# A change to a kernel

A Trainium2 kernel in raw Bass. Each change is traced through the code before it is run; then its result is given, and at the end why.

## The inputs

The reference program's inputs, by name, type and shape:

~~~text
L0_attn_seq: float32 [2, 1024, 128]
L0_attn_W_delta: float32 [128, 128]
L0_attn_b_delta: float32 [128]
L0_attn_W_value: float32 [128, 128]
L0_attn_b_value: float32 [128]
L0_ffn_weight: float32 [128, 128]
L0_ffn_alpha: float32 [1]
L0_ffn_bias: float32 [128]
L1_attn_W_Q: float32 [8, 128, 16]
L1_attn_W_K: float32 [8, 128, 16]
L1_attn_W_V: float32 [8, 128, 16]
L1_attn_W_G: float32 [128, 128]
L1_attn_W_O: float32 [128, 128]
L1_attn_gn_weight: float32 [128]
L1_attn_gn_bias: float32 [128]
L1_ffn_w_gate: float32 [128, 8]
L1_ffn_w_noise: float32 [128, 8]
L1_ffn_Wd: float32 [8, 128, 64]
L1_ffn_bd: float32 [8, 64]
L1_ffn_Wu: float32 [8, 64, 128]
L1_ffn_bu: float32 [8, 128]
~~~

## The kernel

This version passes the check below. Parts that the changes do not touch are left out, as marked.

~~~python
from contextlib import ExitStack
import numpy as np
import concourse.bass as bass
from concourse import mybir
F32 = mybir.dt.float32
F32R = mybir.dt.float32r
ALU = mybir.AluOpType
ACT = mybir.ActivationFunctionType
AX = mybir.AxisListType
P = 128
BATCH, SEQ, DIM = 2, 1024, 128
PAIRS = SEQ // P
HEADS, HEAD = 8, 16
CHUNK = 64
CHUNKS = P // CHUNK
STRIPES = 4
EXPERTS, NECK = 8, 64
DOWN = EXPERTS * NECK // P
EPS = 1e-5
LAG = 3
PEEL = 3
W_PARTS = [("delta", DIM), ("value", DIM), ("ffn", DIM), ("b_delta", 1), ("b_value", 1), ("b_ffn", 1),
           ("alpha", 1)]
V_PARTS = [("qk", 2 * DIM), ("v", DIM), ("g_logit", DIM + EXPERTS), ("o", DIM),
           ("down", EXPERTS * NECK), ("up", DOWN * DIM), ("b_down", DOWN), ("b_up", DIM),
           ("gn_w", DIM), ("gn_b", DIM)]
C_PARTS = [("identity", P), ("causal", CHUNK), ("same_head", DIM), ("even_head", 1), ("odd_head", 1),
           ("descending", BATCH * EXPERTS)]
def columns(parts):
    at, out = 0, {}
    for name, n in parts:
        out[name] = (at, at + n)
        at += n
    return out, at
W_AT, W_N = columns(W_PARTS)
V_AT, V_N = columns(V_PARTS)
C_AT, C_N = columns(C_PARTS)
def constants():
# ... lines 39 to 46 left out
    put("descending", np.tile(np.arange(EXPERTS, 0, -1), BATCH)[None, :])
# ... lines 48 to 61 left out
def two_layers(nc, x, w0, w1, const, tables, gate_rows, out):
    with ExitStack() as ctx:
        def sb(name, *shape):
            return ctx.enter_context(nc.sbuf_tensor(name, [P, *shape], F32))
        def sb_split(name, *shape):
            return [ctx.enter_context(nc.sbuf_tensor(name + part, [P, *shape], F32R)) for part in ("_high", "_low")]
        def sem(name):
            return ctx.enter_context(nc.semaphore(name))
# ... lines 70 to 76 left out
        W = {k: w0_sb[:, a:b] for k, (a, b) in W_AT.items()}
        V = {k: w1_sb[:, a:b] for k, (a, b) in V_AT.items()}
        C = {k: c_sb[:, a:b] for k, (a, b) in C_AT.items()}
# ... lines 80 to 146 left out
        state_b = sb("state_b", BATCH, DIM)
# ... lines 148 to 157 left out
        update = sb("update", BATCH, DIM)
        ps = ctx.enter_context(nc.psum_tensor("ps", [P, 8, 512], F32))
        bank_t = ps[:, 0, 0:256]
        bank_x = ps[:, 0, 256:512]
        bank_dv = ps[:, 1, :]
        bank_up = lambda p: bank_dv[:, 256:512] if isinstance(p, int) and p == PAIRS - 1 else bank_x
        bank_f = ps[:, 2, :]
        g_logits = bank_f[:, 0:BATCH * (DIM + EXPERTS)].rearrange("p (b n) -> p b n", b=BATCH)
# ... lines 166 to 171 left out
        names = """x_first x_next x_rest w0_in w1_in const_in tab_in ones_set zeros_set carry_set state_set v_split_set q_wide_set
# ... lines 173 to 178 left out
            gate_wide_in down_z0 down_z1 hidden_r0 hidden_r1 gated_h_r bias_z moe_z scores_z masked_r state_k0
            state_b_r state_k1 state_a_r y_z y_sq_r y_var_r y_vare_r y_rstd_r y_norm_r y_w_r
            gated_y_r gated_y_T gated_yT_r ret_z sig_moe_r moe_silu_r update_r out_r out_w""".split()
        S = {n: sem(n) for n in names}
        def live(p):
            return not isinstance(p, int) or 0 <= p < PAIRS
        def first(p):
            return isinstance(p, int) and p == 0
        def at_least(p, n):
            return not isinstance(p, int) or p >= n
        def through(p):
            return min(p + 1, PAIRS) if isinstance(p, int) else p + 1
        def all_steps(engine, step):
            for s in range(-1, PEEL):
                step(s)
            with engine.Fori(PEEL + 2, PAIRS + 1) as count:
                step(count - 2)
            for s in range(PAIRS - 1, PAIRS + LAG):
                step(s)
        def pair(buffer, b, p):
            return buffer[:, b, p, :] if isinstance(p, int) else buffer[:, b, bass.ds(p, 1), :]
        def both(buffer, p):
            return buffer[:, :, p, :] if isinstance(p, int) else buffer[:, :, bass.ds(p, 1), :]
        def spread(ap, n, m):
            return ap.rearrange("p (n o) -> p n o", o=1).to_broadcast([P, n, m])
        block = ctx.enter_context(nc.Block())
        @block.sync
        def _(sp):
# ... lines 207 to 215 left out
            def spread_gates(p):
                sp.wait_ge(S["gatesT_r"], p + 1)
                if not first(p):
                    sp.wait_ge(S["gate_wide_in"], p * 32)
                sp.dma_start(gate_rows, gatesT[0:EXPERTS, :]).then_inc(S["gate_rows_w"], 16)
                sp.wait_ge(S["gate_rows_w"], p * 16 + 16)
                if not first(p):
                    sp.wait_ge(S["gated_h_r"], p)
                rows = gate_rows.rearrange("(c h) t -> h c t", h=2)
                for h in range(2):
                    src = rows[h].rearrange("(o c) t -> o c t", o=1).to_broadcast([NECK, DOWN, BATCH * P])
                    sp.dma_start(gate_wide[NECK * h:NECK * (h + 1)], src).then_inc(S["gate_wide_in"], 16)
            def store(p):
                sp.wait_ge(S["out_r"], p + 1)
                o = out.rearrange("b (p t) d -> t b p d", t=P)
                for b in range(BATCH):
                    if isinstance(p, int):
                        dst = o[:, b, p, :]
                    else:
                        dst = o[:, b, bass.ds(p, 1), :]
                    sp.dma_start(dst, pair(out_sb, b, p)).then_inc(S["out_w"], 16)
            def step(s):
                if live(s - 2):
                    spread_gates(s - 2)
                if live(s - 3):
                    store(s - 3)
# ... lines 242 to 244 left out
        def _(pe):
            half = lambda b: slice(b * P, (b + 1) * P)
            def split_product(dst, left, right):
                pe.matmul(dst, left[0], right[1], start=True, stop=False)
                pe.matmul(dst, left[1], right[0], start=False, stop=False)
                return pe.matmul(dst, left[0], right[0], start=False, stop=True)
# ... lines 251 to 253 left out
            pe.wait_ge(S["const_in"], 16)
            def turn_y(p):
                pe.wait_ge(S["gated_y_r"], p + 1)
                if not (isinstance(p, int) and p == PAIRS - 1):
                    pe.wait_ge(S["moe_silu_r"], p + 1)
                for b in range(BATCH):
                    mm = pe.transpose(bank_t[:, half(b)], gated_y[:, b, :], C["identity"])
                mm.then_inc(S["gated_y_T"], 1)
            def turn_x(p):
                pe.wait_ge(S["xn0_r"], p + 1)
                if at_least(p, 2):
                    pe.wait_ge(S["xn1T_r"], p - 1)
                if at_least(p, 4):
                    pe.wait_ge(S["update_r"], p - 3)
                for b in range(BATCH):
                    mm = pe.transpose(bank_x[:, half(b)], xn0[:, b, :], C["identity"])
                mm.then_inc(S["xn0_T"], 1)
            def output(p):
                pe.wait_ge(S["gated_yT_r"], p + 1)
                for b in range(BATCH):
                    mm = pe.matmul(bank_t[:, half(b)], gated_yT[:, half(b)], V["o"], start=True, stop=True)
                mm.then_inc(S["ret_z"], 1)
            def project0(p):
                pe.wait_ge(S["xn0T_r"], p + 1)
                if first(p):
                    pe.wait_ge(S["w0_in"], 16)
                if not first(p):
                    pe.wait_ge(S["x1_r"], p)
                pe.matmul(bank_dv[:, 0:256], W["delta"], xn0T[:], start=True, stop=True)
                pe.matmul(bank_dv[:, 256:512], W["value"], xn0T[:], start=True, stop=True).then_inc(S["dv_z"], 1)
            def project_ffn(p):
                if first(p):
                    pe.wait_ge(S["tern_r"], 1)
                if at_least(p, 2):
                    pe.wait_ge(S["g_silu_r"], p - 1)
                    pe.wait_ge(S["logits_r"], p - 1)
                pe.matmul(bank_f[:, 0:256], w_tern[:], xn0T[:], start=True, stop=True).then_inc(S["ffn_z"], 1)
            def turn_gated0(p):
                pe.wait_ge(S["gated0_r"], p + 1)
                for b in range(BATCH):
                    mm = pe.transpose(bank_dv[:, half(b)], gated0[:, half(b)], C["identity"])
                mm.then_inc(S["gated0_T"], 1)
            def turn_x1(p):
                pe.wait_ge(S["xn1_r"], p + 1)
                pe.wait_ge(S["xn0T_r"], through(p + 1))
                if at_least(p, 3):
                    pe.wait_ge(S["update_r"], p - 2)
                for b in range(BATCH):
                    mm = pe.transpose(bank_t[:, half(b)], xn1[:, b, :], C["identity"])
                mm.then_inc(S["xn1_T"], 1)
            def project_qk(p):
                if first(p):
                    pe.wait_ge(S["w1_in"], 16)
                pe.wait_ge(S["xn1T_r"], p + 1)
                if not first(p):
                    pe.wait_ge(S["xn1T_low_r"], p)
                    pe.wait_ge(S["w1_high_r"], 3)
                    pe.wait_ge(S["w1_low_r"], 3)
                if not first(p):
                    pe.wait_ge(S["hidden_r1"], p)
                for b in range(BATCH):
                    dst = bank_qk[:, b * 256:b * 256 + 256]
                    if first(p):
                        mm = pe.matmul(dst, xn1T_first[:, half(b)], V["qk"], start=True, stop=True)
                    else:
                        mm = split_product(dst, [part[:, half(b)] for part in xn1T], [part[:] for part in w_qk])
                mm.then_inc(S["qk_z"], 1)
            def project_v(p):
                pe.wait_ge(S["xn1T_twice_r"], p + 1)
                if first(p):
                    pe.wait_ge(S["w_v_r"], 1)
                for b in range(BATCH):
                    for k in range(CHUNKS):
                        n = b * CHUNKS + k
                        mm = pe.matmul(bank_v[:, n * DIM:(n + 1) * DIM], xn1T_twice[:, n, :, :].rearrange("p h t -> p (h t)"),
                                       w_v[:], start=True, stop=True)
                mm.then_inc(S["v_z"], 1)
            def project_g(p):
                pe.wait_ge(S["ffn_silu_r"], through(p + 1))
                if not first(p):
                    pe.wait_ge(S["gatesT_r"], p)
                for b in range(BATCH):
                    if first(p):
                        mm = pe.matmul(g_logits[:, b, :], xn1T_first[:, half(b)], V["g_logit"],
                                       start=True, stop=True)
                    else:
                        mm = split_product(g_logits[:, b, :], [part[:, half(b)] for part in xn1T], [part[:] for part in w_g])
                mm.then_inc(S["g_z"], 1)
            def turn_qk(p):
                pe.wait_ge(S["qk_r"], p + 1)
                if not first(p):
                    pe.wait_ge(S["masked_r"], BATCH * p)
                for i in range(2):
                    for b in range(BATCH):
                        mm = pe.transpose(bank_qkT[:, (2 * i + b) * P:(2 * i + b + 1) * P], qk[:, b, i, :],
                                          C["identity"])
                mm.then_inc(S["qk_T"], 1)
            def experts_down(p):
                for c in range(DOWN):
                    if c == 2:
                        pe.wait_ge(S["v_split_r"], p + 1)
                    bank = (bank_qk, bank_v)[c // 2]
                    dst = bank[:, (c % 2) * 256:(c % 2) * 256 + 256]
                    if first(p):
                        mm = pe.matmul(dst, V["down"][:, c * P:(c + 1) * P], xn1T_first[:], start=True, stop=True)
                    else:
                        mm = split_product(dst, [part[:, c * P:(c + 1) * P] for part in w_down], [part[:] for part in xn1T])
                    if c % 2:
                        mm.then_inc(S[f"down_z{c // 2}"], 1)
            def turn_gates(p):
                pe.wait_ge(S["gates_r"], p + 1)
                pe.wait_ge(S["g_silu_r"], p + 1)
                pe.wait_ge(S["ffn_silu_r"], through(p + 2))
                for b in range(BATCH):
                    mm = pe.transpose(bank_f[0:EXPERTS, half(b)], gates[:, b, :], C["identity"])
                mm.then_inc(S["gates_T"], 1)
            def score(p, b):
                if b == 0:
                    pe.wait_ge(S["kT_r"], p + 1)
                    pe.wait_ge(S["q_wide_r"], p + 1)
                    pe.wait_ge(S["qT_r"], p + 1)
                elif not first(p):
                    pe.wait_ge(S["y_w_r"], p)
                for k in range(CHUNKS):
                    mm = pe.matmul(scores[:, b, k * 256:(k + 1) * 256], kT[:, b, k, :, :],
                                   q_wide[:, b, k, :, :].rearrange("p s i -> p (s i)"), start=True, stop=True)
                mm.then_inc(S["scores_z"], 1)
            def add_to_state(p, k):
                rows = slice(64 * k, 64 * k + 64)
                if k == 0:
                    pe.wait_ge(S["v_twice_r"], p + 1)
                    if first(p):
                        pe.wait_ge(S["state_set"], 1)
                        pe.wait_ge(S["zeros_set"], 1)
                        pe.matmul(bank_s, zeros[:, 0:P], zeros[:], start=True, stop=False, skip_group_check=True)
                    else:
                        pe.wait_ge(S["state_a_r"], p)
                else:
                    pe.wait_ge(S["state_b_r"], p + 1)
                for b in range(BATCH):
                    mm = pe.matmul(bank_s[:, b * DIM:(b + 1) * DIM], qk[rows, b, 1, :], v_twice[rows, b, k, :],
                                   start=False, stop=False, skip_group_check=True, tile_position=(64 * k, 0))
                mm.then_inc(S[f"state_k{k}"], 1)
            def read_out(p, k):
                if k == 0:
                    pe.wait_ge(S["masked_r"], BATCH * (p + 1))
                    pe.wait_ge(S["v_split_r"], p + 1)
                rows = slice(64 * k, 64 * k + 64)
                state = (state_a, state_b)[k]
                for b in range(BATCH):
                    at = b * P + k * CHUNK
                    pe.matmul(bank_y[rows, b * DIM:(b + 1) * DIM], qT[:, at:at + CHUNK], state[:, b, :],
                              start=True, stop=False, skip_group_check=True)
                    for i in range(STRIPES):
                        mm = pe.matmul(bank_y[rows, b * DIM + 32 * i:b * DIM + 32 * i + 32],
                                       masked[:, b, k, i, :], v_split[:, b, k, 32 * i:32 * i + 32],
                                       start=False, stop=(i == STRIPES - 1), skip_group_check=True)
                if k == CHUNKS - 1:
                    mm.then_inc(S["y_z"], 1)
            def experts_bias(p):
                pe.wait_ge(S["gatesT_r"], p + 1)
                pe.wait_ge(S["xn1T_r"], through(p + 2))
                pe.wait_ge(S["xn0T_r"], through(p + 3))
                if isinstance(p, int) and p > 0:
                    pe.wait_ge(S["update_r"], p)
                for b in range(BATCH):
                    mm = pe.matmul(bank_up(p)[:, half(b)], gatesT[0:EXPERTS, half(b)], V["b_up"][0:EXPERTS, :],
                                   start=(b == 0), stop=False, skip_group_check=True)
                mm.then_inc(S["bias_z"], 1)
            def experts_up(p):
                pe.wait_ge(S["gated_h_r"], p + 1)
                for b in range(BATCH):
                    for c in range(DOWN):
                        mm = pe.matmul(bank_up(p)[:, half(b)], gated_h[:, c, half(b)], V["up"][:, c * DIM:(c + 1) * DIM],
                                       start=False, stop=(c == DOWN - 1), skip_group_check=True)
                mm.then_inc(S["moe_z"], 1)
            def step(s):
                z, a, b, c, d = s + 1, s, s - 1, s - 2, s - 3
                if live(c):
                    score(c, 0)
                    score(c, 1)
                if live(d):
                    experts_bias(d)
                    if live(c) and not live(b):
                        turn_gates(c)
                    experts_up(d)
                    if not live(c):
                        turn_y(d)
                if live(c):
                    if live(b) or not live(d):
                        turn_gates(c)
                    add_to_state(c, 0)
                if live(b) and not live(c):
                    project_qk(b)
                    project_v(b)
                if live(z) and not live(b):
                    turn_x(z)
                if live(a):
                    turn_gated0(a)
                if live(c):
                    if live(b):
                        project_qk(b)
                    read_out(c, 0)
                    if live(d):
                        turn_y(d)
                    add_to_state(c, 1)
                    read_out(c, 1)
                if live(d):
                    output(d)
                if live(b):
                    if live(c):
                        project_v(b)
                    project_g(b)
                    if live(z):
                        turn_x(z)
                    turn_qk(b)
                    experts_down(b)
                if live(z):
                    project0(z)
                if live(a):
                    turn_x1(a)
                if live(z):
                    project_ffn(z)
            all_steps(pe, step)
        @block.scalar
        def _(act):
            act.dma_start(c_sb[:], const).then_inc(S["const_in"], 16)
            act.wait_ge(S["zeros_set"], 1)
            act.activation(table_load[:], zeros[:, 0:1], ACT.Sigmoid)
            def norm0_out(p):
                act.wait_ge(S["xn0_T"], p + 1)
                if not first(p):
                    act.wait_ge(S["ffn_z"], p)
                act.copy(xn0T[:], bank_x).then_inc(S["xn0T_r"], 1)
            def sigmoids0(p):
                if first(p):
                    act.wait_ge(S["w0_in"], 16)
                    act.wait_ge(S["neg_b_r"], 1)
                act.wait_ge(S["dv_z"], p + 1)
                if not first(p):
                    act.wait_ge(S["drive_r"], p)
                act.activation(delta[:], bank_dv[:, 0:256], ACT.Sigmoid, bias=W["b_delta"]).then_inc(S["delta_r"], 1)
                if not first(p):
                    act.wait_ge(S["scan_r"], 2 * p)
                act.activation(keep[:], bank_dv[:, 0:256], ACT.Sigmoid, bias=neg_b_delta[:], scale=-1.0).then_inc(S["keep_r"], 1)
                act.wait_ge(S["ffn_z"], p + 1)
                if not first(p):
                    act.wait_ge(S["ffn_silu_r"], p)
                act.activation(sig_ffn[:], bank_f[:, 0:256], ACT.Sigmoid, bias=W["b_ffn"]).then_inc(S["sig_ffn_r"], 1)
            def norm1_out(p):
                act.wait_ge(S["xn1_T"], p + 1)
                if not first(p):
                    act.wait_ge(S["down_z1"], p)
                chunks = bank_t.rearrange("p (n o t) -> p n o t", o=1, t=CHUNK).to_broadcast([P, BATCH * CHUNKS, 2, CHUNK])
                act.copy(xn1T_twice[:], chunks).then_inc(S["xn1T_twice_r"], 1)
                dst = xn1T_first if first(p) else xn1T[0]
                act.copy(dst[:], bank_t).then_inc(S["xn1T_r"], 1)
            def weights_high():
                act.wait_ge(S["w1_in"], 16)
                for name, w in (("qk", w_qk), ("g_logit", w_g), ("down", w_down)):
                    act.copy(w[0][:], V[name]).then_inc(S["w1_high_r"], 1)
            def v_out(p):
                act.wait_ge(S["v_z"], p + 1)
                if first(p):
                    act.wait_ge(S["v_split_set"], 1)
                else:
                    act.wait_ge(S["y_z"], p)
                act.copy(v_twice[:].rearrange("p b k d -> p (b k d)"), bank_v).then_inc(S["v_twice_r"], 1)
                for h in range(2):
                    rows = slice(64 * h, 64 * h + 64)
                    of_heads = lambda a: a.rearrange("p (s h d) -> p s h d", h=2, d=HEAD)[:, :, h, :]
                    ins = act.copy(of_heads(v_split[rows].rearrange("p b k d -> p (b k d)")), of_heads(bank_v[rows]))
                ins.then_inc(S["v_split_r"], 1)
            def gate_sigmoid(p):
                act.wait_ge(S["g_z"], p + 1)
                if not first(p):
                    act.wait_ge(S["g_silu_r"], p)
                act.activation(sig_g[:], g_logits[:, :, 0:DIM], ACT.Sigmoid).then_inc(S["sig_g_r"], 1)
            def shares(p):
                act.wait_ge(S["margin_r"], p + 1)
                if not first(p):
                    act.wait_ge(S["gates_r"], p)
                act.activation(share1[:], margin[:], ACT.Sigmoid).then_inc(S["share1_r"], 1)
                act.activation(share2[:], margin[:], ACT.Sigmoid, scale=-1.0).then_inc(S["share2_r"], 1)
            def qk_out(p):
                act.wait_ge(S["qk_T"], p + 1)
                if not first(p):
                    act.wait_ge(S["y_z"], p)
                keys = bank_qkT[:, 256:512].rearrange("p (b k j) -> p (b k) j", b=BATCH, k=CHUNKS)
                spots = kT[:].rearrange("p b k h j -> p (b k) h j")
                act.activation(spots[:, :, 0, :], keys, ACT.Copy, scale=C["even_head"])
                act.activation(spots[:, :, 1, :], keys, ACT.Copy, scale=C["odd_head"]).then_inc(S["kT_r"], 1)
                if first(p):
                    act.wait_ge(S["q_wide_set"], 1)
                for i in range(STRIPES):
                    rows = slice(32 * i, 32 * i + 32)
                    ins = act.copy(q_wide[rows, :, :, i, :].rearrange("p b k j -> p (b k) j"),
                                   bank_qkT[rows, 0:256].rearrange("p (n j) -> p n j", j=CHUNK))
                ins.then_inc(S["q_wide_r"], 1)
                act.copy(qT[:], bank_qkT[:, 0:256]).then_inc(S["qT_r"], 1)
            def gates_out(p):
                act.wait_ge(S["gates_T"], p + 1)
                if not first(p):
                    act.wait_ge(S["bias_z"], p)
                    act.wait_ge(S["gate_rows_w"], p * 16)
                act.copy(gatesT[0:EXPERTS, :], bank_f[0:EXPERTS, 0:256]).then_inc(S["gatesT_r"], 1)
            def experts_relu(p):
                for c in range(DOWN):
                    if c % 2 == 0:
                        act.wait_ge(S[f"down_z{c // 2}"], p + 1)
                    if c == 0 and not first(p):
                        act.wait_ge(S["gated_h_r"], p)
                    bank = (bank_qk, bank_v)[c // 2]
                    ins = act.activation(hidden[:, c, :], bank[:, (c % 2) * 256:(c % 2) * 256 + 256], ACT.Relu,
                                         bias=V["b_down"][:, c:c + 1])
                    if c % 2:
                        ins.then_inc(S[f"hidden_r{c // 2}"], 1)
            def y_out(p):
                act.wait_ge(S["gated_y_T"], p + 1)
                if isinstance(p, int):
                    if p > 0:
                        act.wait_ge(S["ret_z"], p)
                else:
                    act.wait_ge(S["moe_z"], p + 1)
                act.copy(gated_yT[:], bank_t).then_inc(S["gated_yT_r"], 1)
            def group_square(p):
                act.wait_ge(S["y_z"], p + 1)
                if not first(p):
                    act.wait_ge(S["y_var_r"], p)
                act.activation(y_sq[:].rearrange("p g d -> p (g d)"), bank_y, ACT.Square).then_inc(S["y_sq_r"], 1)
            def moe_sigmoid(p):
                act.wait_ge(S["moe_z"], p + 1)
                act.wait_ge(S["masked_r"], BATCH * (p + 1))
                act.activation(sig_moe[:], bank_up(p), ACT.Sigmoid, scale=0.5).then_inc(S["sig_moe_r"], 1)
            def step(s):
                z, a, b, c, d = s + 1, s, s - 1, s - 2, s - 3
                if live(b) and live(c):
                    norm1_out(b)
                if live(a):
                    sigmoids0(a)
                if live(b) and not live(c):
                    norm1_out(b)
                if live(c):
                    shares(c)
                    if live(b):
                        experts_relu(c)
                    gates_out(c)
                    if not live(b):
                        experts_relu(c)
                if live(d):
                    moe_sigmoid(d)
                    y_out(d)
                if live(c):
                    group_square(c)
                if live(b):
                    v_out(b)
                    gate_sigmoid(b)
                    if first(b):
                        weights_high()
                if live(z):
                    norm0_out(z)
                if live(b):
                    qk_out(b)
            all_steps(act, step)
        @block.vector
        def _(dve):
            dve.memset(ones[:], 1.0).then_inc(S["ones_set"], 1)
            dve.memset(carry[:], 0.0).then_inc(S["carry_set"], 1)
            def ternary_mean():
                dve.wait_ge(S["w0_in"], 16)
                dve.tensor_reduce(abs_sum[:], W["ffn"], AX.X, ALU.add, apply_absolute_value=True).then_inc(S["abs_sum_r"], 1)
                dve.tensor_scalar(neg_b_delta[:], W["b_delta"], -1.0, None, ALU.mult).then_inc(S["neg_b_r"], 1)
            def ternary_weights():
                dve.wait_ge(S["abs_total"], 1)
                dve.tensor_scalar(threshold[:, 0:1], bank_f[:, 0:1], 1.0 / (DIM * DIM), 0.7, ALU.mult, ALU.mult).then_inc(S["threshold_m"], 1)
                dve.wait_ge(S["threshold_m"], 1)
                dve.tensor_scalar(threshold[:, 1:2], threshold[:, 0:1], -1.0, None, ALU.mult).then_inc(S["threshold_r"], 1)
                dve.wait_ge(S["threshold_r"], 1)
                dve.tensor_scalar(above[:], W["ffn"], threshold[:, 0:1], None, ALU.is_gt).then_inc(S["above_r"], 1)
                dve.tensor_scalar(below[:], W["ffn"], threshold[:, 1:2], None, ALU.is_lt).then_inc(S["below_r"], 1)
                dve.wait_ge(S["above_r"], 1)
                dve.wait_ge(S["below_r"], 1)
                dve.tensor_tensor(above[:], above[:], below[:], ALU.subtract).then_inc(S["tern_sign"], 1)
                dve.wait_ge(S["tern_sign"], 1)
                dve.tensor_scalar(w_tern[:], above[:], W["alpha"], None, ALU.mult).then_inc(S["tern_r"], 1)
            def centre_values():
                dve.wait_ge(S["w1_in"], 16)
                dve.tensor_reduce(v_sum[:], V["v"].rearrange("p (h d) -> p h d", d=HEAD), AX.X, ALU.add).then_inc(S["v_sum_r"], 1)
                dve.wait_ge(S["v_sum_r"], 1)
                dve.scalar_tensor_tensor(w_v[:].rearrange("p (h d) -> p h d", d=HEAD), spread(v_sum[:], HEADS, HEAD), -1.0 / HEAD,
                                         V["v"].rearrange("p (h d) -> p h d", d=HEAD), ALU.mult, ALU.add).then_inc(S["w_v_r"], 1)
            def normalise(p, buffer, moments, rstd, xn, n):
                dve.wait_ge(S[f"rstd{n}_r"], p + 1)
                dve.wait_ge(S[f"moments{n}_r"], p + 1)
                for b in range(BATCH):
                    ins = dve.tensor_scalar(xn[:, b, :], pair(buffer, b, p), moments[:, b, 0:1], rstd[:, b:b + 1],
                                            ALU.subtract, ALU.mult)
                ins.then_inc(S[f"xn{n}_r"], 1)
            def norm0_stats(p, b):
                dve.wait_ge(S["x_first"], 16)
                if b == 0 and not first(p):
                    near = isinstance(p, int) and p < 3
                    dve.wait_ge(S["x_next" if near else "x_rest"], 16 * BATCH)
                ins = dve.bn_stats(stats0[:, b, :], pair(x_sb, b, p))
                if b == BATCH - 1:
                    ins.then_inc(S["stats0_r"], 1)
            def norm0_moments(p):
                dve.wait_ge(S["x_first"], 16)
                dve.wait_ge(S["stats0_r"], p + 1)
                if not first(p):
                    dve.wait_ge(S["xn0_r"], p)
                for b in range(BATCH):
                    ins = dve.bn_aggr(moments0[:, b, :], stats0[:, b, :])
                ins.then_inc(S["moments0_r"], 1)
            def norm0(p):
                if not first(p):
                    dve.wait_ge(S["xn0_T"], p)
                normalise(p, x_sb, moments0, rstd0, xn0, 0)
            def driven(p):
                dve.wait_ge(S["delta_r"], p + 1)
                dve.wait_ge(S["keep_r"], p + 1)
                if not first(p):
                    dve.wait_ge(S["scan_r"], 2 * p)
                dve.scalar_tensor_tensor(drive[:], bank_dv[:, 256:512], W["b_value"], delta[:], ALU.add,
                                         ALU.mult).then_inc(S["drive_r"], 1)
            def recurrence(p, b):
                dve.wait_ge(S["drive_r"], p + 1)
                if first(p):
                    dve.wait_ge(S["carry_set"], 1)
                elif b == 0:
                    dve.wait_ge(S["carry_r"], p)
                    dve.wait_ge(S["gated0_r"], p)
                at = slice(b * P, (b + 1) * P)
                dve.tensor_tensor_scan(scan[:, b, :], keep[:, at], drive[:, at], carry[:, b:b + 1],
                                       ALU.mult, ALU.add).then_inc(S["scan_r"], 1)
            def silu0(p):
                dve.wait_ge(S["sig_ffn_r"], p + 1)
                if not first(p):
                    dve.wait_ge(S["gated0_r"], p)
                dve.scalar_tensor_tensor(ffn_silu[:], bank_f[:, 0:256], W["b_ffn"], sig_ffn[:], ALU.add,
                                         ALU.mult).then_inc(S["ffn_silu_r"], 1)
            def carry_over(p):
                dve.wait_ge(S["scan_r"], p * 2 + 2)
                dve.tensor_copy(carry[:], scan[:, :, P - 1]).then_inc(S["carry_r"], 1)
            def residual0(p):
                dve.wait_ge(S["gated0_T"], p + 1)
                dve.tensor_tensor(both(x1_sb, p), bank_dv[:, 0:256].rearrange("p (b d) -> p b d", b=BATCH), both(x_sb, p),
                                  ALU.add).then_inc(S["x1_r"], 1)
            def norm1_stats(p):
                dve.wait_ge(S["x_first"], 16)
                dve.wait_ge(S["x1_r"], p + 1)
                for b in range(BATCH):
                    ins = dve.bn_stats(stats1[:, b, :], pair(x1_sb, b, p))
                ins.then_inc(S["stats1_r"], 1)
            def norm1_moments(p):
                dve.wait_ge(S["x_first"], 16)
                dve.wait_ge(S["stats1_r"], p + 1)
                if not first(p):
                    dve.wait_ge(S["xn1_r"], p)
                for b in range(BATCH):
                    ins = dve.bn_aggr(moments1[:, b, :], stats1[:, b, :])
                ins.then_inc(S["moments1_r"], 1)
            def norm1(p):
                if not first(p):
                    dve.wait_ge(S["xn1_T"], p)
                normalise(p, x1_sb, moments1, rstd1, xn1, 1)
            def rotate(p):
# ... lines 721 to 725 left out
                for i, dst in enumerate((by_cos, by_sin)):
                    t = tab[:, p, i, :] if isinstance(p, int) else tab[:, bass.ds(p, 1), i, :].rearrange("p o d -> p (o d)")
                    for b in range(BATCH):
                        ins = dve.tensor_tensor(dst[:, b, :].rearrange("p (c t) -> p c t", t=2),
# ... lines 730 to 732 left out
            def gate_silu(p):
                dve.wait_ge(S["sig_g_r"], p + 1)
                if not first(p):
                    dve.wait_ge(S["g_b_r"], p)
                dve.tensor_tensor(g_silu[:], g_logits[:, :, 0:DIM], sig_g[:], ALU.mult).then_inc(S["g_silu_r"], 1)
            def logits_out(p):
                dve.wait_ge(S["sig_g_r"], p + 1)
                dve.tensor_copy(logits[:], g_logits[:, :, DIM:]).then_inc(S["logits_r"], 1)
            def largest(p, n):
                dve.wait_ge(S[("logits_r", "rest_r")[n - 1]], p + 1)
                values, top = ((logits, top1), (rest, top2))[n - 1]
                dve.tensor_reduce(top[:], values[:], AX.X, ALU.max).then_inc(S[f"top{n}_r"], 1)
            def where_largest(p, n):
                values, top = ((logits, top1), (rest, top2))[n - 1]
                dve.wait_ge(S[f"top{n}_r"], p + 1)
                dve.tensor_tensor(is_top[:], values[:], spread(top[:], BATCH, EXPERTS), ALU.is_equal).then_inc(S[f"istop{n}_r"], 1)
            def order_keys(p, n):
                dve.wait_ge(S[f"istop{n}_r"], p + 1)
                dve.tensor_tensor(is_top[:], is_top[:], C["descending"].rearrange("p (b e) -> p b e", b=BATCH),
                                  ALU.mult).then_inc(S[f"firstkey{n}_r"], 1)
            def first_key(p, n):
                dve.wait_ge(S[f"firstkey{n}_r"], p + 1)
                dve.tensor_reduce(first_at[:], is_top[:], AX.X, ALU.max).then_inc(S[f"first{n}_r"], 1)
            def one_hot(p, n):
                dve.wait_ge(S[f"first{n}_r"], p + 1)
                hot = (hot1, hot2)[n - 1]
                if n == 1 and not first(p):
                    dve.wait_ge(S["gates_r"], p)
                dve.tensor_tensor(hot[:], is_top[:], spread(first_at[:], BATCH, EXPERTS), ALU.is_equal).then_inc(S[f"hot{n}_r"], 1)
            def without_first(p):
                dve.wait_ge(S["hot1_r"], p + 1)
                dve.scalar_tensor_tensor(rest[:], hot1[:], -3.0e38, logits[:], ALU.mult, ALU.add).then_inc(S["rest_r"], 1)
            def lead(p):
                dve.wait_ge(S["top2_r"], p + 1)
                dve.tensor_tensor(margin[:], top1[:], top2[:], ALU.subtract).then_inc(S["margin_r"], 1)
            def weigh(p):
                dve.wait_ge(S["share1_r"], p + 1)
                dve.wait_ge(S["share2_r"], p + 1)
                dve.wait_ge(S["hot2_r"], p + 1)
                dve.tensor_tensor(hot1[:], hot1[:], spread(share1[:], BATCH, EXPERTS), ALU.mult).then_inc(S["part1_r"], 1)
                dve.tensor_tensor(hot2[:], hot2[:], spread(share2[:], BATCH, EXPERTS), ALU.mult).then_inc(S["part2_r"], 1)
                dve.wait_ge(S["part1_r"], p + 1)
                dve.wait_ge(S["part2_r"], p + 1)
                if not first(p):
                    dve.wait_ge(S["gates_T"], p)
                dve.tensor_tensor(gates[:], hot1[:], hot2[:], ALU.add).then_inc(S["gates_r"], 1)
            def gate_hidden(p):
                dve.wait_ge(S["hidden_r1"], p + 1)
                dve.wait_ge(S["gate_wide_in"], p * 32 + 32)
                if not first(p):
                    dve.wait_ge(S["moe_z"], p)
                dve.tensor_tensor(gated_h[:], hidden[:], gate_wide[:], ALU.mult).then_inc(S["gated_h_r"], 1)
            def mask_scores(p, b):
                if first(p):
                    dve.wait_ge(S["const_in"], 16)
                dve.wait_ge(S["scores_z"], BATCH * p + b + 1)
                if b == 0 and not first(p):
                    dve.wait_ge(S["y_z"], p)
                causal = C["causal"].rearrange("p (o i) -> p o i", o=1).to_broadcast([P, CHUNKS * STRIPES, CHUNK])
                dve.tensor_tensor(masked[:, b].rearrange("p k s i -> p (k s) i"),
                                  scores[:, b, :].rearrange("p (n i) -> p n i", i=CHUNK), causal,
                                  ALU.mult).then_inc(S["masked_r"], 1)
            def state_out(p, k):
                dve.wait_ge(S[f"state_k{k}"], p + 1)
                dst, done = ((state_b, "state_b_r"), (state_a, "state_a_r"))[k]
                if k == 0 and not first(p):
                    dve.wait_ge(S["y_z"], p)
                same = C["same_head"].rearrange("p (o d) -> p o d", o=1).to_broadcast([P, BATCH, DIM])
                dve.tensor_tensor(dst[:], bank_s.rearrange("p (b d) -> p b d", b=BATCH), same, ALU.mult).then_inc(S[done], 1)
            def group_weigh(p):
                dve.wait_ge(S["g_w_r"], p + 1)
                dve.wait_ge(S["y_sq_r"], p + 1)
                if not first(p):
                    dve.wait_ge(S["y_norm_r"], p)
                dve.tensor_tensor(y_w[:].rearrange("p g d -> p (g d)"), bank_y, g_w[:].rearrange("p b d -> p (b d)"),
                                  ALU.mult).then_inc(S["y_w_r"], 1)
            def group_variance(p):
                dve.wait_ge(S["y_sq_r"], p + 1)
                if not first(p):
                    dve.wait_ge(S["y_vare_r"], p)
                dve.tensor_reduce(y_var[:], y_sq[:], AX.X, ALU.add).then_inc(S["y_var_r"], 1)
            def moe_out(p):
                dve.wait_ge(S["sig_moe_r"], p + 1)
                dve.wait_ge(S["y_rstd_r"], p + 1)
                dve.scalar_tensor_tensor(moe_silu[:], bank_up(p), 0.5, sig_moe[:], ALU.mult,
                                         ALU.mult).then_inc(S["moe_silu_r"], 1)
            def combine(p):
                dve.wait_ge(S["ret_z"], p + 1)
                dve.wait_ge(S["moe_silu_r"], p + 1)
                dve.wait_ge(S["y_rstd_r"], p + 1)
                dve.tensor_tensor(update[:].rearrange("p b d -> p (b d)"), bank_t, moe_silu[:],
                                  ALU.mult).then_inc(S["update_r"], 1)
            def step(s):
                z, a, b, c, d = s + 1, s, s - 1, s - 2, s - 3
                if live(c):
                    largest(c, 1)
                if live(z):
                    norm0_stats(z, 0)
                if live(c):
                    where_largest(c, 1)
                if live(z):
                    norm0_stats(z, 1)
                if live(c):
                    order_keys(c, 1)
                if live(z):
                    norm0_moments(z)
                    if first(z):
                        ternary_mean()
                    if not live(c):
                        norm0(z)
                    if first(z):
                        ternary_weights()
                if live(c):
                    first_key(c, 1)
                    one_hot(c, 1)
                    without_first(c)
                    largest(c, 2)
                    where_largest(c, 2)
                    lead(c)
                if live(a):
                    driven(a)
                if live(c):
                    order_keys(c, 2)
                if live(a):
                    recurrence(a, 0)
                if live(c):
                    first_key(c, 2)
                if live(a):
                    recurrence(a, 1)
                if live(c):
                    one_hot(c, 2)
                if live(a):
                    silu0(a)
                if live(c):
                    weigh(c)
                    mask_scores(c, 0)
                    mask_scores(c, 1)
                if live(a):
                    carry_over(a)
                if live(z):
                    if live(c):
                        norm0(z)
                if live(d):
                    moe_out(d)
                if live(c):
                    state_out(c, 0)
                if live(b):
                    if not live(c):
                        rotate(b)
                if live(a):
                    residual0(a)
                if live(b):
                    if live(c):
                        rotate(b)
                if live(a):
                    norm1_stats(a)
                    norm1_moments(a)
                if live(c):
                    state_out(c, 1)
                if live(d):
                    combine(d)
                if live(c):
                    group_weigh(c)
                    group_variance(c)
                if live(a):
                    norm1(a)
                    if first(a):
                        centre_values()
                if live(b):
                    gate_silu(b)
                    logits_out(b)
                if live(c):
                    gate_hidden(c)
            all_steps(dve, step)
        @block.gpsimd
        def _(pool):
            pool.memset(zeros[:], 0.0).then_inc(S["zeros_set"], 1)
            pool.memset(state_a[:], 0.0).then_inc(S["state_set"], 1)
            pool.memset(v_split[:], 0.0).then_inc(S["v_split_set"], 1)
            pool.memset(q_wide[:], 0.0).then_inc(S["q_wide_set"], 1)
            pool.memset(neg_half[:], -0.5).then_inc(S["neg_half_set"], 1)
            def inverse_root(p, moments, var, rstd, n):
                pool.wait_ge(S["neg_half_set"], 1)
                pool.wait_ge(S[f"moments{n}_r"], p + 1)
                pool.tensor_scalar(var[:], moments[:, :, 1], EPS, 1.0, ALU.add, ALU.mult).then_inc(S[f"var{n}_r"], 1)
                pool.wait_ge(S[f"var{n}_r"], p + 1)
                if not first(p):
                    pool.wait_ge(S[f"xn{n}_r"], p)
                pool.tensor_tensor(rstd[:], var[:], neg_half[:, 0:BATCH], ALU.pow).then_inc(S[f"rstd{n}_r"], 1)
            def weights_low():
                pool.wait_ge(S["w1_in"], 16)
                for i, (name, w) in enumerate((("qk", w_qk), ("g_logit", w_g), ("down", w_down))):
                    pool.wait_ge(S["w1_high_r"], i + 1)
                    pool.tensor_tensor(w[1][:], V[name], w[0][:].bitcast(F32), ALU.subtract).then_inc(S["w1_low_r"], 1)
            def norm1_low(p):
                pool.wait_ge(S["xn1T_r"], p + 1)
                pool.wait_ge(S["down_z1"], p)
                pool.tensor_tensor(xn1T[1][:].rearrange("p (n t) -> p n t", t=CHUNK), xn1T_twice[:, :, 0, :],
                                   xn1T[0][:].bitcast(F32).rearrange("p (n t) -> p n t", t=CHUNK),
                                   ALU.subtract).then_inc(S["xn1T_low_r"], 1)
            def gate0(p):
                pool.wait_ge(S["scan_r"], p * 2 + 2)
                pool.wait_ge(S["ffn_silu_r"], p + 1)
                if not first(p):
                    pool.wait_ge(S["gated0_T"], p)
                pool.tensor_tensor(gated0[:], scan[:].rearrange("p b t -> p (b t)"), ffn_silu[:], ALU.mult).then_inc(S["gated0_r"], 1)
            def rotate(p):
                pool.wait_ge(S["rot2_r"], p + 1)
                if not first(p):
                    pool.wait_ge(S["state_k1"], p)
                o = qk[:].rearrange("p b i (c t) -> p (b i c) t", t=2)
                c = by_cos[:].rearrange("p b (c t) -> p (b c) t", t=2)
                n = by_sin[:].rearrange("p b (c t) -> p (b c) t", t=2)
                pool.tensor_tensor(o[:, :, 0], c[:, :, 0], n[:, :, 1], ALU.subtract)
                pool.tensor_tensor(o[:, :, 1], c[:, :, 1], n[:, :, 0], ALU.add).then_inc(S["qk_r"], 1)
            def group_root(p):
                pool.wait_ge(S["neg_half_set"], 1)
                pool.wait_ge(S["y_var_r"], p + 1)
                pool.tensor_scalar(y_vare[:], y_var[:], 1.0 / HEAD, EPS, ALU.mult, ALU.add).then_inc(S["y_vare_r"], 1)
                pool.wait_ge(S["y_vare_r"], p + 1)
                if not first(p):
                    pool.wait_ge(S["y_norm_r"], p)
                pool.tensor_tensor(y_rstd[:], y_vare[:], neg_half[:], ALU.pow).then_inc(S["y_rstd_r"], 1)
            def gate_affine(p):
                if first(p):
                    pool.wait_ge(S["w1_in"], 16)
                pool.wait_ge(S["g_silu_r"], p + 1)
                if not first(p):
                    pool.wait_ge(S["y_w_r"], p)
                    pool.wait_ge(S["gated_y_r"], p)
                wide = lambda a: a.rearrange("p (o d) -> p o d", o=1).to_broadcast([P, BATCH, DIM])
                pool.tensor_tensor(g_w[:], g_silu[:], wide(V["gn_w"]), ALU.mult).then_inc(S["g_w_r"], 1)
                pool.tensor_tensor(g_b[:], g_silu[:], wide(V["gn_b"]), ALU.mult).then_inc(S["g_b_r"], 1)
            def group_norm(p):
                pool.wait_ge(S["y_rstd_r"], p + 1)
                pool.wait_ge(S["y_w_r"], p + 1)
                pool.tensor_tensor(y_norm[:], y_w[:], spread(y_rstd[:], BATCH * HEADS, HEAD), ALU.mult).then_inc(S["y_norm_r"], 1)
            def group_out(p):
                pool.wait_ge(S["y_norm_r"], p + 1)
                pool.wait_ge(S["g_b_r"], p + 1)
                pool.wait_ge(S["y_w_r"], p + 1)
                pool.tensor_tensor(gated_y[:].rearrange("p b d -> p (b d)"), y_norm[:].rearrange("p g d -> p (g d)"),
                                   g_b[:].rearrange("p b d -> p (b d)"), ALU.add).then_inc(S["gated_y_r"], 1)
            def residual1(p):
                pool.wait_ge(S["update_r"], p + 1)
                pool.tensor_tensor(both(out_sb, p), update[:], both(x1_sb, p), ALU.add).then_inc(S["out_r"], 1)
            def step(s):
                z, a, b, c, d = s + 1, s, s - 1, s - 2, s - 3
                if live(d):
                    group_norm(d)
                if live(z):
                    inverse_root(z, moments0, var0, rstd0, 0)
                if live(b) and not first(b):
                    norm1_low(b)
                if live(a):
                    gate0(a)
                if live(d):
                    group_out(d)
                if live(c):
                    gate_affine(c)
                if live(b):
                    rotate(b)
                if live(a):
                    inverse_root(a, moments1, var1, rstd1, 1)
                if first(b):
                    weights_low()
                if live(d):
                    residual1(d)
                if live(c):
                    group_root(c)
            all_steps(pool, step)
def kernel(L0_attn_seq, L0_attn_W_delta, L0_attn_b_delta, L0_attn_W_value, L0_attn_b_value, L0_ffn_weight,
# ... lines 1005 to 1026 left out
    args = [nc.dram_tensor(k, v.shape, F32, kind="ExternalInput").ap() for k, v in arrays.items()]
    gate_rows = nc.dram_tensor("gate_rows", (EXPERTS, BATCH * P), F32, kind="Internal").ap()
    out = nc.dram_tensor("out", (BATCH, SEQ, DIM), F32, kind="ExternalOutput").ap()
# ... lines 1030 to 1033 left out
~~~

## The check

Each version is built for the chip and then run in the instruction-level simulator with its race detector on. The run must end, and the outputs must be finite and agree with the reference within bounds. A version can fail by a data race, a semaphore race, a deadlock, NaN or inf, wrong values, a read of memory that it has not written, or a refusal by the build. The simulator fills memory that was never written with NaN and refuses most reads of bytes that still belong to an earlier tile.

## Change 1, to the kernel above

~~~diff
--- before.py
+++ after.py
@@ -429,20 +429,24 @@
                 mm.then_inc(S["moe_z"], 1)
             def step(s):
                 z, a, b, c, d = s + 1, s, s - 1, s - 2, s - 3
+                if live(d) and not live(a):
+                    experts_bias(d)
+                    experts_up(d)
                 if live(c):
                     score(c, 0)
+                    if not live(b):
+                        turn_gates(c)
                     score(c, 1)
-                if live(d):
+                if live(d) and live(a):
                     experts_bias(d)
-                    if live(c) and not live(b):
-                        turn_gates(c)
                     experts_up(d)
-                    if not live(c):
-                        turn_y(d)
-                if live(c):
-                    if live(b) or not live(d):
+                if live(c):
+                    if live(b):
                         turn_gates(c)
                     add_to_state(c, 0)
+                if live(d) and not live(b):
+                    turn_y(d)
+                    output(d)
                 if live(b) and not live(c):
                     project_qk(b)
                     project_v(b)
@@ -454,16 +458,19 @@
                     if live(b):
                         project_qk(b)
                     read_out(c, 0)
-                    if live(d):
+                    if live(d) and live(b):
                         turn_y(d)
-                    add_to_state(c, 1)
+                    if live(b):
+                        add_to_state(c, 1)
                     read_out(c, 1)
-                if live(d):
+                if live(d) and live(b):
                     output(d)
                 if live(b):
-                    if live(c):
+                    if live(c) and live(a):
                         project_v(b)
                     project_g(b)
+                    if not live(a):
+                        project_v(b)
                     if live(z):
                         turn_x(z)
                     turn_qk(b)
@@ -597,17 +604,23 @@
                     shares(c)
                     if live(b):
                         experts_relu(c)
-                    gates_out(c)
-                    if not live(b):
-                        experts_relu(c)
+                        gates_out(c)
                 if live(d):
                     moe_sigmoid(d)
+                if live(c) and not live(b):
+                    gates_out(c)
+                if live(d):
                     y_out(d)
+                if live(c) and not live(b):
+                    experts_relu(c)
                 if live(c):
                     group_square(c)
                 if live(b):
-                    v_out(b)
+                    if live(a):
+                        v_out(b)
                     gate_sigmoid(b)
+                    if not live(a):
+                        v_out(b)
                     if first(b):
                         weights_high()
                 if live(z):
@@ -865,6 +878,8 @@
                     silu0(a)
                 if live(c):
                     weigh(c)
+                    if live(d) and not live(b):
+                        moe_out(d)
                     mask_scores(c, 0)
                     mask_scores(c, 1)
                 if live(a):
@@ -872,7 +887,7 @@
                 if live(z):
                     if live(c):
                         norm0(z)
-                if live(d):
+                if live(d) and (live(b) or not live(c)):
                     moe_out(d)
                 if live(c):
                     state_out(c, 0)
@@ -887,20 +902,26 @@
                 if live(a):
                     norm1_stats(a)
                     norm1_moments(a)
-                if live(c):
+                if live(c) and live(b):
                     state_out(c, 1)
                 if live(d):
                     combine(d)
                 if live(c):
+                    if not live(b):
+                        group_variance(c)
                     group_weigh(c)
-                    group_variance(c)
+                    if live(b):
+                        group_variance(c)
                 if live(a):
                     norm1(a)
                     if first(a):
                         centre_values()
                 if live(b):
+                    if not live(a):
+                        logits_out(b)
                     gate_silu(b)
-                    logits_out(b)
+                    if live(a):
+                        logits_out(b)
                 if live(c):
                     gate_hidden(c)
             all_steps(dve, step)
~~~

### Trace

1. The hunks, in order.
   - PE `step`, start: `experts_bias(d)` and `experts_up(d)` go first when `a` is dead. `turn_gates(c)` moves between the two `score` calls when `b` is dead. `turn_y(d)`, `output(d)` follow `add_to_state(c, 0)` when `b` is dead. These touch banks 0 and 1, `bank_f`, `scores` and `bank_s`.
   - PE `step`, middle: `add_to_state(c, 1)` is issued only if `live(b)`. `project_v(b)` follows `project_g(b)` when `a` is dead.
   - ACT: `moe_sigmoid(d)` moves before `gates_out(c)`, and `y_out(d)` before `experts_relu(c)`, when `b` is dead. `v_out` follows `gate_sigmoid` when `a` is dead.
   - DVE: `moe_out(d)` precedes `mask_scores` when `b` is dead. `state_out(c, 1)` is issued only if `live(b)`. `group_variance` and `group_weigh` swap, and `logits_out` and `gate_silu` swap.

2. Which trips change. With PAIRS 8, s runs -1..2, then 3..6 in the loop, then 7..10.
   - s=2 has c=0, d=-1 and a, b live, so its order is as before.
   - A loop trip has symbolic p, every `live` is true, so its order is as before too.
   - s=8 has b=7, c=6, d=5 and `a` dead. s=9 has c=7, d=6 and `b` dead. s=10 has d=7 only.
   - Only s=8, 9 and 10 can differ.

3. PE at s=8: bias(5), up(5), score(6,0), score(6,1), turn_gates(6), add_to_state(6,0), project_qk(7), read_out(6,0), turn_y(5), add_to_state(6,1), read_out(6,1), output(5), project_g(7), project_v(7), turn_qk(7), experts_down(7).
   - Can the early bias(5) hit bank 0 while someone reads it? It waits `xn1T_r` >= through(7)=8, after ACT's copy of `bank_t`. It waits `xn0T_r` 8 and `update_r` 5, after `combine(4)` read `bank_t`.
   - `xn1T_r` 8 comes from `norm1_out(7)`, first on ACT at s=8. That needs `xn1_T` 8 and `down_z1` 7, both from PE at s=7. No cycle.

4. The swap of project_g and project_v at s=8. `project_g(7)` needs `gatesT_r` 7 from `gates_out(6)`, which ACT issues before its d work, after `gates_T` 7 on PE earlier in the step. `project_v(7)` keeps `xn1T_twice_r` 8, and `hidden_r1` 7 in `project_qk(7)` covers the old `bank_v` contents.
   On ACT, `gate_sigmoid(7)` then `v_out(7)` need `g_z` 8, then `v_z` 8 and `y_z` 7; PE gives them in that order. `experts_down(7)` still waits `v_split_r` 8 before writing `bank_v`. Closed.

5. DVE `logits_out(7)` before `gate_silu(7)`: both only read `g_logits`, each with `sig_g_r` 8. `turn_gates(7)` overwrites `bank_f` after `g_silu_r` 8, and `gates_r` 8 follows the logits chain. Closed.

6. s=9 for a cycle. PE: bias(6), up(6), score(7,0), turn_gates(7), score(7,1), add_to_state(7,0), turn_y(6), output(6), read_out(7,0), read_out(7,1).
   - up(6) waits `gated_h_r` 7 from the end of DVE s=8.
   - ACT: shares(7), moe_sigmoid(6) on `moe_z` 7 and `masked_r` 14, gates_out(7) on `gates_T` 8, y_out(6), experts_relu(7), group_square(7).
   - DVE: weigh(7) after `share1_r`/`share2_r` 8, moe_out(6) on `sig_moe_r` 7, mask_scores, state_out(7,0), combine(6), group_variance(7), group_weigh(7).
   - turn_y(6) waits `moe_silu_r` 7; moe_out(6) now precedes the masks and depends only on up(6), ACT and Pool's `y_rstd_r` 7. score(7,1) waits `y_w_r` 7, met at s=8. Each wait has an earlier producer, so there is no hang here.

7. Bank 0 at s=9. turn_y(6) writes `bank_t` in the same bank as `bank_x`, which `moe_sigmoid(6)` and `moe_out(6)` read. The wait on `moe_silu_r` 7 follows both. output(6) waits `gated_yT_r` 7. The accumulation in `bank_x` has ended before the transpose, so clearing bits there costs nothing. The swap of variance and weigh keeps `y_sq_r` 8 in front of each read. Closed.

8. The removed pair at c=7: `add_to_state(7,1)` and `state_out(7,1)`. Does a count miss? `state_k1` stays at 7 and `state_a_r` at 7; `rotate` on Pool waits `state_k1` p, at most 7, and `add_to_state(7,0)` waits `state_a_r` 7. No printed wait asks for 8. The final state is not needed by a later pair either.

9. The waits that left with it. `add_to_state(p,1)` carried `pe.wait_ge(S["state_b_r"], p + 1)`. Who else on PE waits it? `read_out` waits only under `if k == 0:`, on `masked_r` 16 and `v_split_r` 8. `read_out(7,1)` takes `state = (state_a, state_b)[k]`, that is `state_b`, as the moving operand.
   The writer is DVE `state_out(7,0)`: it waits `state_k0` 8, writes `state_b`, and increments `state_b_r` to 8.

10. Does another wait order that write before the read? `state_out(7,0)` stands after mask_scores(7,1) on DVE, so `masked_r` 16 shows only that earlier instructions completed. `moe_silu_r` 7 is from moe_out(6), earlier still. `gated_y_r` 7 is Pool's group_out(6), and `gated_yT_r` 7 is ACT's y_out(6); neither waits on anything at or after state_out(7,0). PE's own `state_k0` increment orders DVE after PE, not the reverse.
    The Trainium skill's overview says engines run independently and synchronise only through semaphores. So nothing orders the DVE write of `state_b` and the PE read at pair 7, on any schedule. The ACT round trip for output(6) may delay the read, but that is timing, not order.

11. s=10: bias(7) uses `bank_dv` with `update_r` 7 and `gatesT_r` 8; turn_y(7) follows up(7), and output(7) follows its copy. Before that, combine(6) has read `bank_t`, by `update_r` 7. Closed.

12. Weighing: the reordered tails keep their waits, with no hang and no missing count. The one fault is the dropped `state_b_r` 8 before `read_out(7,1)`, unordered on every schedule. Stale values in `state_b` could follow from it, but the race detector meets the unordered access first. The forecast is a data race on `state_b` between DVE and PE in the s=9 step.

Verdict before the run: it fails with a data race (chance of passing: 4 in 100).

### Result

The version failed with a data race.

~~~text
RaceCondition: Single-core race (core 0)
READ(state_b) without proper synchronization with prior op WRITE(state_b) which is DVE instruction #389, but this READ is only synchronized with DVE instructions through #388.
Prior Instruction I-1718 : DVE TensorTensor wait:S[y_z]>=7 out=[dt.float32@state_b_set:[[256, 128], [1, 256]]] in=[dt.float32@ps_set+3584:[[4096, 128], [1, 256]], dt.float32@c_sb_set+192:[[338, 128], [0, 2], [1, 128]]] op=AluOpType.mult  update:S[state_b_r]++1
Current Instruction I-739 :  PE Matmult out=[dt.float32@ps_set+265216:[[4096, 64], [1, 128]]] in=[dt.float32@state_b_set:[[256, 128], [1, 128]], dt.float32@qT_set+64:[[256, 128], [1, 64]]] start_tensor_calc=True stop_tensor_calc=False tile_size=(128, 64) tile_position=(0, 64) 
~~~

## Trying a fix

Steps 9 and 10 found this fault: I-739 is `read_out(7, 1)` on PE reading `state_b`, and I-1718, DVE #389, is `state_out(7, 0)`, one past the #388 that PE had waited for. The repair gives `read_out` its own `state_b_r` wait for k of 1.

~~~diff
--- before.py
+++ after.py
@@ -399,4 +399,6 @@
                     pe.wait_ge(S["masked_r"], BATCH * (p + 1))
                     pe.wait_ge(S["v_split_r"], p + 1)
+                else:
+                    pe.wait_ge(S["state_b_r"], p + 1)
                 rows = slice(64 * k, 64 * k + 64)
                 state = (state_a, state_b)[k]
~~~

At pair 7 the wait asks for `state_b_r` 8. `state_out(7, 0)` gives it after `state_k0` 8 and `y_z` 7, both raised by PE before this wait, so no cycle forms. For earlier pairs `add_to_state(p, 1)` already waited for the same count, so nothing changes there. The final state update stays removed. The remaining risk is a fault in the reordered tail, perhaps over a left-out bank layout, that the first race hid. Chance of passing: 90 in 100.

The patched version passed the check.

The pass confirms the missing `state_b_r` wait and that the reordered tails hold no second fault the check reports; the patched version was not run on a chip. It cures the fault and gives up no part of the change. For pairs 0 to 6 the new wait repeats the one in `add_to_state(p, 1)`. `read_out(p, 0)` still borrows its `state_a_r` wait from `add_to_state(p, 0)`, which is issued at each pair, so nothing needs mending there.

## Why change 1 failed

The rule, from the message and the Trainium skill's overview, is that engines run in parallel and only a semaphore orders them. In the passing kernel `add_to_state(c, 1)` stood just before `read_out(c, 1)` on the same queue, so its wait protected the read as well.

A chip could be harmed too: only timing keeps PE from reading pair 6's state, which would give wrong rows for the last 64-row chunk of pair 7 (not run).

The trace in hindsight. Steps 9 and 10 decided it, and both hold. One phrase in step 4 is loose: PE raises `y_z` 7 in `read_out(6, 1)`, before `g_z` 8 and not after it, which leaves the step's conclusion standing. The patched version keeps the same reordered tails, so its pass settles for the simulator the doubts closed in steps 3 to 8 and 11: the early bias, the `project_v` move, no cycle at s=9, bank 0, and no count missing. The stale values of step 12 were not shown by a run.

To carry over. When a change skips a call on some trips, list the waits that call made and check which later instructions relied on them, on the same engine or, through its later increments, on another, here the `state_b_r` wait that `read_out(c, 1)` borrowed from `add_to_state(c, 1)`.
